# A change to a kernel

A Trainium2 kernel in Tile. Each change is traced through the code before it is run; then its result is given, and at the end why.

## The inputs

From the reference program:

~~~python
kernel_name = 'mk_xattn_ffn_d2_seqx_r4_06b957'
~~~

The reference program's inputs, by name, type and shape:

~~~text
x: float32 [4, 512, 512]
fside_BxS2xS2_0: float32 [4, 512, 512]
ctx_1024: float32 [4, 512, 256]
L0_ffn_lut: float32 [16]
L0_ffn_gate_idx: int32 [1376, 512]
L0_ffn_up_idx: int32 [1376, 512]
L0_ffn_down_idx: int32 [512, 1376]
L1_xattn_in_proj_w: float32 [512, 256]
L1_xattn_conv_w: float32 [512, 1, 4]
L1_xattn_conv_b: float32 [512]
L1_xattn_x_proj_w: float32 [48, 512]
L1_xattn_dt_proj_w: float32 [512, 16]
L1_xattn_dt_proj_b: float32 [512]
L1_xattn_A_log: float32 [512, 16]
L1_xattn_D: float32 [512]
L1_ffn_gate_w: float32 [512, 32]
L1_ffn_w_gate: float32 [32, 512, 192]
L1_ffn_w_up: float32 [32, 512, 192]
L1_ffn_w_down: float32 [32, 192, 512]
~~~

## The kernel

This version passes the check below. Parts that the changes do not touch are left out, as marked.

~~~python
# ... lines 1 to 5 stand in the diff
from concourse._compat import with_exitstack
from concourse.masks import make_identity, make_upper_triangular
F32 = mybir.dt.float32
BF16 = mybir.dt.bfloat16
F16 = mybir.dt.float16
I32 = mybir.dt.int32
U32 = mybir.dt.uint32
AF = mybir.ActivationFunctionType
ALU = mybir.AluOpType
AX = mybir.AxisListType
PSUM = bass.MemoryType.PSUM
DRAM = bass.MemoryType.DRAM
P = 128
NB = 4
S = 512
HID = 512
NT = NB * S // P
TPB = S // P
KH = HID // P
DC = 256
INTER = 1376
NLUT = 16
NIC = -(-INTER // P)
NST = 16
RANK = 16
NE = 32
# ... lines 32 to 40 stand in the diff
MAGIC = 12582912.0
class Kernel:
    def __init__(self, tc, t):
        self.tc, self.nc, self.t = tc, tc.nc, t
    def constants(self, ctx):
        nc, tc = self.nc, self.tc
        self.const = ctx.enter_context(tc.tile_pool(name="const", bufs=1))
        self.small = ctx.enter_context(tc.tile_pool(name="small", bufs=2))
        self.dram = ctx.enter_context(tc.tile_pool(name="dram", bufs=1, space=DRAM))
        c = self.const
        self.ident = c.tile([P, P], F32, name="ident")
        make_identity(nc, self.ident)
        self.identb = c.tile([P, P], BF16, name="identb")
        nc.vector.tensor_copy(self.identb, self.ident)
        self.magic = c.tile([P, 1], F32, name="magic")
        nc.vector.memset(self.magic, MAGIC)
        self.half = c.tile([P, 4], F32, name="half")
        nc.vector.memset(self.half, 0.5)
        self.mhalf = c.tile([P, 4], F32, name="mhalf")
        nc.vector.memset(self.mhalf, -0.5)
        self.x = c.tile([P, NT, HID], F32, name="x")
    def banks(self, ctx, **bufs):
        self.bufs = bufs
        self.ps = ctx.enter_context(self.tc.tile_pool(name="ps", bufs=2, space=PSUM))
    def bank(self, tag, name, dtype=F32):
        return self.ps.tile([P, 512], dtype, tag=tag, name=name, bufs=self.bufs[tag])
    def layernorm(self, dst, src, n):
# ... lines 68 to 74 left out
        nc.vector.tensor_scalar(rs, mv[:, :, 1], LN_EPS, None, ALU.add)
        nc.gpsimd.tensor_tensor(rs, rs, self.mhalf[:, :n], ALU.pow)
        for i in range(n):
            nc.vector.tensor_scalar(
                dst[:, i, :], src[:, i, :], mv[:, i, 0:1], rs[:, i : i + 1], ALU.subtract, ALU.mult
            )
    def column_absmax(self, rows, n, width, name):
        nc = self.nc
        am = self.small.tile([P, KH], F32, tag=f"am_{name}", name=f"am_{name}")
        for k in range(width // P):
            pt = self.bank("t", "pt_am")
            for i in range(n):
                nc.tensor.transpose(pt[:, i * P : (i + 1) * P], rows[:, i, k * P : (k + 1) * P], self.ident)
            nc.vector.tensor_reduce(am[:, k : k + 1], pt[:, : n * P], AX.X, ALU.max, apply_absolute_value=True)
        return am
    def smoothing(self, am_x, am_w, nk):
# ... lines 91 to 95 left out
        nc.vector.scalar_tensor_tensor(s[:, :nk], am_x[:, :nk], Q_EPS, inv[:, :nk], ALU.max, ALU.mult)
# ... lines 97 to 100 left out
    def along_free(self, col, nk, name):
        pt = self.bank("t", f"pt_{name}")
        for k in range(nk):
            self.nc.tensor.matmul(
                pt[:, k * P : (k + 1) * P],
                lhsT=col[:, k : k + 1].to_broadcast([P, P]),
                rhs=self.ident,
# ... lines 108 to 110 left out
        return pt
    def quantize(self, pool, rows, n, width, col, name):
        nc = self.nc
        nk = width // P
        bc = self.along_free(col, nk, f"col_{name}")
        nc.vector.tensor_tensor(
            rows, rows, bc[:, :width].unsqueeze(1).to_broadcast([P, n, width]), ALU.mult
# ... lines 118 to 120 left out
        nc.vector.tensor_reduce(sc, rows, AX.X, ALU.max, apply_absolute_value=True)
        nc.vector.tensor_scalar(sc, sc, Q_EPS, 1.0 / QMAX, ALU.max, ALU.mult)
        nc.vector.reciprocal(iv, sc)
        for i in range(n):
            nc.scalar.activation(
                rows[:, i, :], rows[:, i, :], AF.Identity, bias=self.magic, scale=iv[:, i : i + 1]
            )
        q = pool.tile([P, n, width], BF16, tag="q", name=f"q_{name}")
        nc.vector.tensor_scalar(q, rows, MAGIC, None, ALU.subtract)
        qT = pool.tile([P, nk, n * P], BF16, tag=f"qT_{name}", name=f"qT_{name}", bufs=1)
        for k in range(nk):
            pt = self.bank("t", "pt_q", BF16)
            for i in range(n):
                nc.tensor.transpose(pt[:, i * P : (i + 1) * P], q[:, i, k * P : (k + 1) * P], self.identb)
            nc.scalar.copy(qT[:, k, :], pt[:, : n * P])
        return qT, sc
    def scales_row(self, pool, sc, name):
        row = pool.tile([P, TPB * P], F32, tag="sc_row", name=f"row_{name}", bufs=1)
        self.nc.scalar.copy(row, self.along_free(sc, TPB, name))
        return row
    def smooth_quant(self, ap, b):
# ... lines 142 to 144 left out
        w = ap.tile([P, TPB, HID], F32, tag="w", name="w", bufs=1)
        nc.sync.dma_start(out=w, in_=t["fside"][b].rearrange("(i p) d -> p i d", p=P))
        dw = ap.tile([P, TPB, DC], F32, tag="dw", name="dw")
        nc.sync.dma_start(out=dw, in_=t["ctx"][b].rearrange("(i p) d -> p i d", p=P))
        yield
        xn = ap.tile([P, TPB, HID], F32, tag="xn", name="xn", bufs=1)
        self.layernorm(xn, xb, TPB)
        am_x = self.column_absmax(xn, TPB, HID, "x")
        yield
        am_w = self.column_absmax(w, TPB, HID, "w")
        am_d = self.column_absmax(dw, TPB, DC, "d")
        yield
        s, inv = self.smoothing(am_x, am_w, KH)
        xT, x_sc = self.quantize(ap, xn, TPB, HID, inv, "x")
        yield
        wT, w_sc = self.quantize(ap, w, TPB, HID, s, "w")
        yield
        w_row = self.scales_row(ap, w_sc, "w")
        a = ap.tile([P, TPB, DC], F32, tag="a", name="a", bufs=1)
        for i in range(TPB):
            ph = self.bank("m", "ph")
            for k in range(KH):
                nc.tensor.matmul(
                    ph, lhsT=xT[:, k, i * P : (i + 1) * P], rhs=wT[:, k, :], start=k == 0, stop=k == KH - 1
                )
            h = ap.tile([P, HID], F32, tag="h", name="h")
            nc.vector.scalar_tensor_tensor(h, ph, x_sc[:, i : i + 1], w_row, ALU.mult, ALU.mult)
            nc.scalar.activation(a[:, i, :], h[:, :DC], AF.Silu)
            nc.vector.tensor_tensor(a[:, i, :], a[:, i, :], h[:, DC:], ALU.mult)
            yield
# ... lines 175 to 177 left out
        yield
        dT, d_sc = self.quantize(ap, dw, TPB, DC, s, "d")
        yield
        d_row = self.scales_row(ap, d_sc, "d")
        for i in range(TPB):
            po = self.bank("m", "po")
            for k in range(DC // P):
                nc.tensor.matmul(
                    po, lhsT=aT[:, k, i * P : (i + 1) * P], rhs=dT[:, k, :], start=k == 0, stop=k == DC // P - 1
# ... lines 187 to 191 left out
    def lut_tables(self, c, wp):
# ... lines 193 to 195 left out
        self.wd = wp.tile([P, NIC, HID], F32, name="wd")
# ... lines 197 to 199 left out
        nc.gpsimd.iota(pi, pattern=[[0, 2]], base=0, channel_multiplier=1)
# ... lines 201 to 217 left out
        nc.gpsimd.iota(ci, pattern=[[1, 32]], base=0, channel_multiplier=0)
        cf = c.tile([P, 32], F32, name="lut_cf")
        nc.vector.tensor_copy(cf, ci)
        part = c.tile([P, 4], BF16, name="lut_part")
        parts = c.tile([P, 3, 4], F32, name="lut_parts")
# ... lines 223 to 236 left out
        for k in range(NIC):
            rows = min(P, INTER - k * P)
            jobs.append((self.wd[:rows, k, :], "down_idx", k * P, rows, 0, HID, HID))
        self.jobs = []
        for i, job in enumerate(jobs):
            _, name, r0, rows, a, n, _ = job
# ... lines 243 to 247 left out
    def lut_weights(self, pool, jobs):
        nc = self.nc
        for sc, (dst, _, _, rows, a, n, step) in jobs:
# ... lines 251 to 256 left out
            pt = [self.bank("yd"[i], f"pw{i}") for i in range(n // step)]
            for g in range(4):
                oh = pool.tile([P, 4 * INTER // 2], BF16, tag="oh", name="oh")
# ... lines 260 to 276 left out
    def lut_ffn(self, bp, b):
        nc = self.nc
        W = 2 * P
        for hb in range(TPB // 2):
            xb = self.x[:, b * TPB + 2 * hb : b * TPB + 2 * hb + 2, :]
            xn = bp.tile([P, 2, HID], F32, tag="xn", name="xn", bufs=1)
            self.layernorm(xn, xb, 2)
            xT = bp.tile([P, KH, W], F32, tag="xT", name="xT", bufs=1)
            for k in range(0, KH, 2):
                pt = self.bank("t", "pt_x")
                for kk in range(2):
                    for i in range(2):
                        nc.tensor.transpose(
                            pt[:, kk * W + i * P : kk * W + (i + 1) * P],
                            xn[:, i, (k + kk) * P : (k + kk + 1) * P],
                            self.ident,
                        )
                nc.scalar.copy(xT[:, k : k + 2, :], pt.rearrange("p (k w) -> p k w", k=2))
            yield
            h = bp.tile([P, NIC, W], F32, tag="h", name="h", bufs=1)
            for c in range(NIC):
                m = min(P, INTER - c * P)
                pg = self.bank("m", "pgu")
                for j, w in enumerate((self.wg, self.wu)):
                    for k in range(KH):
                        nc.tensor.matmul(
                            pg[:m, j * W : (j + 1) * W],
                            lhsT=w[:, k, c * P : c * P + m],
                            rhs=xT[:, k, :],
# ... lines 306 to 308 left out
                g = bp.tile([P, W], F32, tag="g", name="g")
                nc.scalar.activation(g[:m, :], pg[:m, :W], AF.Tanh, scale=0.5)
                nc.vector.scalar_tensor_tensor(g[:m, :], g[:m, :], 1.0, pg[:m, :W], ALU.add, ALU.mult)
                nc.vector.scalar_tensor_tensor(h[:m, c, :], g[:m, :], 0.5, pg[:m, W:], ALU.mult, ALU.mult)
                yield
            for i in range(2):
                po = self.bank("t", "po_f")
                for c in range(NIC):
                    m = min(P, INTER - c * P)
                    nc.tensor.matmul(
                        po,
                        lhsT=h[:m, c, i * P : (i + 1) * P],
                        rhs=self.wd[:m, c, :],
                        start=c == 0,
                        stop=c == NIC - 1,
                    )
                nc.vector.tensor_tensor(xb[:, i, :], xb[:, i, :], po, ALU.add)
                yield
    def scan_weights(self, mp):
        nc, t = self.nc, self.t
        self.in_w = mp.tile([P, DC // P, HID], F32, name="in_w", bufs=1)
        nc.sync.dma_start(out=self.in_w, in_=t["in_w"].rearrange("(k p) e -> p k e", p=P))
        self.xp_w = mp.tile([P, KH, RANK + 2 * NST], F32, name="xp_w", bufs=1)
        nc.sync.dma_start(out=self.xp_w, in_=t["xp_w"].rearrange("(k p) e -> p k e", p=P))
        self.dt_w = mp.tile([RANK, HID], F32, name="dt_w", bufs=1)
        nc.sync.dma_start(out=self.dt_w, in_=t["dt_w"])
        self.conv_w = mp.tile([P, KH, 4], F32, name="conv_w", bufs=1)
        nc.sync.dma_start(out=self.conv_w, in_=t["conv_w"])
        self.vecs = mp.tile([P, 3, KH], F32, name="vecs", bufs=1)
        for i, v in enumerate(("conv_b", "dt_b", "D")):
            nc.sync.dma_start(out=self.vecs[:, i, :], in_=t[v])
        nc.vector.tensor_scalar(self.conv_w, self.conv_w, 0.5, None, ALU.mult)
        nc.vector.tensor_scalar(self.vecs[:, 0, :], self.vecs[:, 0, :], 0.5, None, ALU.mult)
        self.A = mp.tile([P, KH, NST], F32, name="A", bufs=1)
        nc.sync.dma_start(out=self.A, in_=t["A_log"])
        nc.scalar.activation(self.A, self.A, AF.Exp)
        nc.vector.tensor_scalar(self.A, self.A, -1.0, None, ALU.mult)
        self.xdbl = self.dram.tile([NB, 3, NST, S], F32, name="xdbl")
    def scan(self, mp, b):
        nc, t = self.nc, self.t
        conv_b, dt_b, skip = (self.vecs[:, i, :] for i in range(3))
        cT = mp.tile([P, DC // P, S], F32, tag="sz", name="cT", bufs=1)
        nc.sync.dma_start(out=cT, in_=t["ctxT"][b].rearrange("(k p) l -> p k l", p=P))
        u = mp.tile([P, KH, S], F32, tag="u", name="u", bufs=1)
        for e in range(KH):
            pi = self.bank("d", "pi")
# ... lines 355 to 358 left out
            xin = mp.tile([P, S + 3], F32, tag="dBu", name="xin", bufs=3)
            nc.gpsimd.memset(xin[:, :3], 0.0)
            nc.scalar.copy(xin[:, 3:], pi)
            acc = mp.tile([P, S], F32, tag="sc", name="acc", bufs=3)
            nc.scalar.activation(
                acc, pi, AF.Identity, bias=conv_b[:, e : e + 1], scale=self.conv_w[:, e, 3:4]
            )
            for j in (2, 1, 0):
                nc.vector.scalar_tensor_tensor(
                    acc, xin[:, j : j + S], self.conv_w[:, e, j : j + 1], acc, ALU.mult, ALU.add
                )
            nc.scalar.activation(u[:, e, :], acc, AF.Tanh)
            nc.vector.scalar_tensor_tensor(u[:, e, :], u[:, e, :], 1.0, acc, ALU.add, ALU.mult)
            yield
        px = self.bank("d", "px")
        nx = RANK + 2 * NST
        for e in range(KH):
            nc.tensor.matmul(px[:nx, :], lhsT=self.xp_w[:, e, :], rhs=u[:, e, :], start=e == 0, stop=e == KH - 1)
        xd = mp.tile([nx, S], F32, tag="xd", name="xd", bufs=1)
        nc.scalar.copy(xd, px[:nx, :])
        nc.sync.dma_start(out=self.xdbl[b].rearrange("g n l -> (g n) l"), in_=xd)
        dt = mp.tile([P, KH, S], F32, tag="dt", name="dt", bufs=1)
        dtu = mp.tile([P, KH, S], F32, tag="dtu", name="dtu", bufs=1)
        lost = mp.tile([P, KH, S], F32, tag="sz", name="lost", bufs=1)
        for e in range(KH):
            pd = self.bank("d", "pd")
# ... lines 385 to 388 left out
            nc.vector.tensor_scalar(dt[:, e, :], pd, dt_b[:, e : e + 1], 0.0, ALU.add, ALU.max)
        nc.scalar.activation(dtu, dtu, AF.Exp, scale=-1.0)
        nc.vector.tensor_scalar(lost, dtu, 1.0, -1.0, ALU.add, ALU.add)
        nc.vector.tensor_tensor(lost, dtu, lost, ALU.subtract)
        nc.scalar.activation(dtu, dtu, AF.Ln, bias=1.0)
        nc.vector.tensor_tensor(dtu, dtu, lost, ALU.add)
        nc.vector.tensor_tensor(dt, dt, dtu, ALU.add)
        nc.gpsimd.tensor_tensor(dtu, dt, u, ALU.mult)
        yield
        py = [None] * KH
        width = self.bufs["y"]
        for e0 in range(0, KH, width):
            for e in range(e0, e0 + width):
                py[e] = self.bank("y", f"py{e}")
            for n in range(NST):
                bc = mp.tile([P, 2, S], F32, tag="bc", name="bc", bufs=3)
                nc.sync.dma_start(out=bc, in_=self.xdbl[b, 1:3, n, :].partition_broadcast(P))
                for e in range(e0, e0 + width):
                    st = self.bank("d", "st")
                    nc.scalar.activation(st, dt[:, e, :], AF.Exp, scale=self.A[:, e, n : n + 1])
                    dBu = mp.tile([P, S], F32, tag="dBu", name="dBu", bufs=3)
                    nc.gpsimd.tensor_tensor(dBu, dtu[:, e, :], bc[:, 0, :], ALU.mult)
                    nc.vector.tensor_tensor_scan(st, st, dBu, 0.0, ALU.mult, ALU.add)
                    sc = mp.tile([P, S], F32, tag="sc", name="sc", bufs=3)
                    nc.vector.tensor_tensor(sc, st, bc[:, 1, :], ALU.mult)
                    nc.tensor.matmul(py[e], lhsT=self.ident, rhs=sc, start=n == 0, stop=n == NST - 1)
                    yield
            for e in range(e0, e0 + width):
                nc.vector.scalar_tensor_tensor(
                    u[:, e, :], u[:, e, :], skip[:, e : e + 1], py[e], ALU.mult, ALU.add
                )
        self.scanned = u
    def gate(self, mp, b):
        nc = self.nc
        xb = self.x[:, b * TPB : (b + 1) * TPB, :]
        sz = mp.tile([P, TPB, HID], F32, tag="sz", name="sz", bufs=1)
        self.layernorm(sz, xb, TPB)
        th = mp.tile([P, KH, S], F32, tag="dt", name="th", bufs=1)
        nc.scalar.activation(th, sz, AF.Tanh, scale=0.5)
        nc.vector.scalar_tensor_tensor(sz, th, 1.0, sz, ALU.add, ALU.mult)
        for e in range(KH):
            y = self.scanned[:, e, :]
            nc.vector.scalar_tensor_tensor(y, sz[:, e, :], 0.5, y, ALU.mult, ALU.mult)
            pt = self.bank("d", "pt_y")
            for i in range(TPB):
# ... lines 434 to 445 stand in the diff
        self.ones = c.tile([P, P], BF16, name="ones", bufs=1)
        nc.vector.memset(self.ones, 1.0)
        def iota(n, step, base, mult, name):
            i = c.tile([P, n], I32, name=f"{name}_i", bufs=1)
            nc.gpsimd.iota(i, pattern=[[step, n]], base=base, channel_multiplier=mult)
            f = c.tile([P, n], F32, name=name, bufs=1)
# ... lines 452 to 488 stand in the diff
            xT = rp.tile([P, KH * P], F32, tag="xT", name="xT_r", bufs=1)
            nc.scalar.copy(xT, pt)
            for k in range(KH):
                nc.tensor.matmul(
                    pl[:, i * NE : (i + 1) * NE],
                    lhsT=xT[:, k * P : (k + 1) * P],
                    rhs=self.gate_w[:, k, :],
                    start=k == 0,
                    stop=k == KH - 1,
                )
            yield
        def tl(shape, dtype, name):
            return rp.tile(shape, dtype, tag=name, name=name, bufs=1)
        G = TPB * NE
        pr = tl([P, TPB, NE], F32, "pr")
        m = tl([P, TPB], F32, "mx")
        logits = pl[:, :G].rearrange("p (i e) -> p i e", i=TPB)
        nc.vector.tensor_reduce(m, logits, AX.X, ALU.max)
        nc.vector.tensor_tensor(pr, logits, m.unsqueeze(2).to_broadcast([P, TPB, NE]), ALU.subtract)
        nc.scalar.activation(pr, pr, AF.Exp)
# ... lines 509 to 515 stand in the diff
            nc.vector.max_index(sel[:, i, :], top[:, i, :], pr[:, i, :])
        nc.vector.tensor_reduce(m, top, AX.X, ALU.add)
        nc.vector.reciprocal(m, m)
# ... lines 519 to 542 stand in the diff
            nc.tensor.matmul(pp[:, i * NE : (i + 1) * NE], lhsT=self.ones, rhs=seen, start=False, stop=True)
            nc.vector.tensor_tensor(seen, seen, mask[:, i, :], ALU.add)
        oh4 = oh.rearrange("p (i k) e -> p i k e", i=TPB)
        pos = pp[:, :G].rearrange("p (i e) -> p i e", i=TPB)
        nc.vector.tensor_tensor(oh4, oh4, pos.unsqueeze(2).to_broadcast([P, TPB, TOPK, NE]), ALU.mult)
# ... lines 548 to 705 stand in the diff
def weave(*streams):
    streams = [[0, n, g] for g, n in streams]
    while streams:
        s = min(streams, key=lambda s: s[0] / s[1])
        s[0] += 1
        if next(s[2], StopIteration) is StopIteration:
            streams.remove(s)
@with_exitstack
# ... lines 714 to 719 stand in the diff
        bp = ffn.enter_context(tc.tile_pool(name="bp", bufs=2, side="right"))
        first = k.lut_ffn(bp, 0)
        with tc.tile_pool(name="ap", bufs=2) as ap, tc.tile_pool(name="lp", bufs=2) as lp:
            k.lut_tables(wp, wp)
            sq = [k.smooth_quant(ap, b) for b in range(NB)]
            half = 2 * KH
            weave((sq[0], 18), (k.lut_weights(lp, k.jobs[:half]), 4 * half))
            weave((sq[1], 18), (k.lut_weights(lp, k.jobs[half : 2 * half]), 4 * half), (islice(first, 6), 7))
# ... lines 728 to 759 stand in the diff
        return v.reshape(KH, P, *v.shape[1:]).swapaxes(0, 1)
    a = {
        "x": i["x"],
        "fside": i["fside_BxS2xS2_0"],
        "ctx": i["ctx_1024"],
        "ctxT": i["ctx_1024"].transpose(0, 2, 1),
        "lut": i["L0_ffn_lut"],
        "gate_idx": i["L0_ffn_gate_idx"].T,
        "up_idx": i["L0_ffn_up_idx"].T,
        "down_idx": i["L0_ffn_down_idx"].T,
        "in_w": i["L1_xattn_in_proj_w"].T,
        "conv_w": col(i["L1_xattn_conv_w"][:, 0, :]),
        "conv_b": col(i["L1_xattn_conv_b"]),
        "xp_w": i["L1_xattn_x_proj_w"].T,
        "dt_w": i["L1_xattn_dt_proj_w"].T,
        "dt_b": col(i["L1_xattn_dt_proj_b"]),
        "A_log": col(i["L1_xattn_A_log"]),
        "D": col(i["L1_xattn_D"]),
        "gate_w": i["L1_ffn_gate_w"],
# ... lines 779 to 783 left out
def kernel(**inputs):
    import concourse.bacc as bacc
    from concourse.bass_utils import run_bass_kernel_spmd
    nc = bacc.Bacc("TRN2", target_bir_lowering=False, num_devices=1)
    arrays = _layouts(inputs)
    t = {
        n: nc.dram_tensor(f"in_{n}", a.shape, mybir.dt.from_np(a.dtype), kind="ExternalInput").ap()
        for n, a in arrays.items()
    }
    t["out"] = nc.dram_tensor("out_0", (NB, S, HID), F32, kind="ExternalOutput").ap()
# ... lines 794 to 797 left out
~~~

## The check

Each version is built for the chip and then run in the instruction-level simulator with its race detector on. The run must end, and the outputs must be finite and agree with the reference within bounds. A version can fail by a data race, a semaphore race, a deadlock, NaN or inf, wrong values, a read of memory that it has not written, or a refusal by the build. The simulator fills memory that was never written with NaN and refuses most reads of bytes that still belong to an earlier tile. Tile gives a tile its slot at its first write; tiles of one tag take their slots in the order in which the code first writes them, while other ready work may be reordered; a deadlock over slots is found when the kernel is built.

## Change 1, to the kernel above

~~~diff
--- before.py
+++ after.py
@@ -1,5 +1,5 @@
 from contextlib import ExitStack
-from itertools import islice
+from itertools import chain, islice
 import concourse.bass as bass
 import concourse.tile as tile
 from concourse import mybir
@@ -32,9 +32,11 @@
 TOPK = 8
 EI = 192
 CAP = 2 * (NB * S * TOPK // NE)
-SB = CAP // P
-GROUPS = (((0, 1, 2), 448), ((3,), 192))
-CHAINS = 4
+SLOTS = 576
+EARLY = 12
+ROOM = (448, 192)
+CHAINS = 8
+ROW = HID + NE
 LN_EPS = 1e-5
 Q_EPS = 1e-6
 QMAX = 127.0
@@ -434,12 +436,13 @@
                 nc.tensor.transpose(pt[:, i * P : (i + 1) * P], y[:, i * P : (i + 1) * P], self.ident)
             xe = xb[:, :, e * P : (e + 1) * P]
             nc.vector.tensor_tensor(xe, xe, pt.rearrange("p (i d) -> p i d", i=TPB), ALU.add)
+            yield
     def routing_constants(self, rp):
         nc, t = self.nc, self.t
         c = rp
         self.gate_w = c.tile([P, KH, NE], F32, name="gate_w", bufs=1)
         nc.sync.dma_start(out=self.gate_w, in_=t["gate_w"].rearrange("(k p) e -> p k e", p=P))
-        tri = c.tile([P, P], F32, tag="xn", name="tri", bufs=1)
+        tri = c.tile([P, P], F32, tag="xn", name="tri", bufs=2)
         make_upper_triangular(nc, tri, 1.0, diag=False)
         self.tri = c.tile([P, P], BF16, name="trib", bufs=1)
         nc.vector.tensor_copy(self.tri, tri)
@@ -452,37 +455,53 @@
             nc.vector.tensor_copy(f, i)
             return f
         self.i_e = iota(NE, 1, 0, 0, "i_e")
-        self.i_tok = iota(NT, P, 0, 1, "i_tok")
-        self.seen = [c.tile([P, NE], BF16, name=f"seen{g}", bufs=1) for g in range(3)]
+        self.i_tok = iota(NT, P, 1, 1, "i_tok")
+        row = iota(1, 0, 0, 1, "i_row")
+        self.chosen = c.tile([P, NT, TOPK], F32, name="chosen", bufs=1)
+        self.xln = [
+            self.dram.tile([n * S + 1, ROW], F32, name=f"xln{g}") for g, n in enumerate((NB - 1, NB))
+        ]
+        zero = c.tile([P, 2 * HID], F32, tag="oh", name="zero", bufs=1)
+        nc.vector.memset(zero, 0.0)
+        for xln in self.xln:
+            nc.sync.dma_start(out=xln[0:1, :], in_=zero[0:1, :ROW])
+        self.sums = [self.dram.tile([NB * S + 2 * P, HID], F32, name=f"sums{i}") for i in range(2)]
+        self.kept = self.dram.tile([NB * S, HID], F32, name="kept")
+        self.spare = c.tile([P, 2], F32, name="spare", bufs=1)
+        nc.vector.tensor_scalar(self.spare[:, 0:1], row, float(NE * SLOTS), None, ALU.add)
+        nc.vector.tensor_scalar(self.spare[:, 1:2], row, float(NE * CAP), None, ALU.add)
+        self.no_row = c.tile([P, 1], F32, name="no_row", bufs=1)
+        nc.vector.tensor_scalar(self.no_row, row, float(NB * S + 1), None, ALU.add)
+        self.tables = [
+            [self.dram.tile([NE * n + P, 1], F32, name=f"table{n}_{g}_{j}") for j in range(chains)]
+            for g, (n, chains) in enumerate(((SLOTS, CHAINS), (SLOTS, CHAINS), (CAP, CHAINS // 2)))
+        ]
+        self.clear(zero, self.tables[0] + self.tables[1], SLOTS)
+        self.more_p = c.tile([P, 1], F32, name="more_p", bufs=1)
+        nc.vector.memset(self.more_p, 0.0)
+        self.seen = [c.tile([P, NE], BF16, name=f"seen{g}", bufs=1) for g in range(2)]
         for seen in self.seen:
             nc.vector.memset(seen, 0.0)
-        self.chosen = c.tile([P, NT, TOPK], F32, name="chosen", bufs=1)
-        self.gates = c.tile([P, NT, TOPK], F32, name="gates", bufs=1)
-        self.slots = c.tile([P, NT, TOPK], I32, name="slots", bufs=1)
-        self.xln = [
-            self.dram.tile([n * S, HID], F32, name=f"xln{g}")
-            for g, n in enumerate((*(len(batches) for batches, _ in GROUPS), NB))
-        ]
-        zero = c.tile([NE, CAP], F32, tag="zero", name="zero", bufs=1)
-        nc.vector.memset(zero, 0.0)
-        self.tables, self.ybuf = [], []
-        for g, n in enumerate((*(n for _, n in GROUPS), CAP)):
-            tables = [self.dram.tile([NE * n, 1], F32, name=f"table{g}_{j}") for j in range(CHAINS)]
-            for table in tables:
-                nc.sync.dma_start(out=table.rearrange("(e n) o -> e (n o)", n=n), in_=zero[:, :n])
-            self.tables.append(tables)
-            self.ybuf.append(self.dram.tile([NE * n, HID], F32, name=f"ybuf{g}"))
+    def clear(self, zero, tables, n):
+        nc = self.nc
+        for table in tables:
+            nc.sync.dma_start(out=table[: NE * n].rearrange("(e n) o -> e (n o)", n=n), in_=zero[:NE, :n])
+        for s in self.sums:
+            nc.sync.dma_start(
+                out=s.rearrange("(a p) d -> p a d", p=P),
+                in_=zero[:, :HID].unsqueeze(1).to_broadcast([P, NT + 2, HID]),
+            )
     def route(self, rp, b):
         nc = self.nc
         t0 = b * TPB
-        group = next(g for g, (batches, _) in enumerate(GROUPS) if b in batches)
-        first = GROUPS[group][0][0] * TPB
         pl = self.bank("t", "pl")
         for i in range(TPB):
-            xn = rp.tile([P, 1, HID], F32, tag="xn", name="xn_r", bufs=1)
+            xn = rp.tile([P, 1, HID], F32, tag="xn", name="xn_r", bufs=2)
             self.layernorm(xn, self.x[:, t0 + i : t0 + i + 1, :], 1)
-            r0 = (t0 - first + i) * P
-            nc.sync.dma_start(out=self.xln[group][r0 : r0 + P, :], in_=xn[:, 0, :])
+            r0 = 1 + (t0 + i) * P
+            for xln in self.xln[b == NB - 1 :]:
+                nc.sync.dma_start(out=xln[r0 : r0 + P, :HID], in_=xn[:, 0, :])
+            nc.sync.dma_start(out=self.kept[r0 - 1 : r0 - 1 + P, :], in_=self.x[:, t0 + i, :])
             pt = self.bank("t", "pt_r")
             for k in range(KH):
                 nc.tensor.transpose(pt[:, k * P : (k + 1) * P], xn[:, 0, k * P : (k + 1) * P], self.ident)
@@ -509,7 +528,7 @@
         nc.vector.tensor_reduce(m, pr, AX.X, ALU.add)
         nc.vector.reciprocal(m, m)
         nc.vector.tensor_tensor(pr, pr, m.unsqueeze(2).to_broadcast([P, TPB, NE]), ALU.mult)
-        top = self.gates[:, t0 : t0 + TPB, :]
+        top = tl([P, TPB, TOPK], F32, "top")
         sel = tl([P, TPB, TOPK], U32, "sel")
         for i in range(TPB):
             nc.vector.max(top[:, i, :], pr[:, i, :])
@@ -519,24 +538,39 @@
         nc.vector.tensor_tensor(top, top, m.unsqueeze(2).to_broadcast([P, TPB, TOPK]), ALU.mult)
         nc.vector.tensor_copy(self.chosen[:, t0 : t0 + TPB, :], sel)
         yield
-        yield from self.place(rp, b, group, GROUPS[group][1], first)
-    def place(self, rp, b, g, n, first):
+        last = b == NB - 1
+        if last:
+            nc.vector.memset(self.seen[0][:, :EARLY], 0.0)
+        oh = self.one_hot(rp, b)
+        w = tl([P, TPB, NE], F32, "pr")
+        ow = tl([P, TPB * TOPK, NE], F32, "ow")
+        nc.vector.tensor_tensor(
+            ow, oh, top.rearrange("p i k -> p (i k)").unsqueeze(2).to_broadcast([P, TPB * TOPK, NE]), ALU.mult
+        )
+        nc.vector.tensor_reduce(w, ow.rearrange("p (i k) e -> p i e k", i=TPB), AX.X, ALU.add)
+        r0 = 1 + t0 * P
+        for xln in self.xln[last:]:
+            nc.sync.dma_start(out=xln[r0 : r0 + S, HID:].rearrange("(i p) e -> p i e", p=P), in_=w)
+        yield from self.place(rp, b, oh, self.seen[0], self.tables[last], SLOTS, (ROOM[last], SLOTS))
+    def one_hot(self, rp, b):
+        oh = rp.tile([P, TPB * TOPK, NE], F32, tag="oh", name="oh", bufs=1)
+        chosen = self.chosen[:, b * TPB : (b + 1) * TPB, :].rearrange("p i k -> p (i k)")
+        self.nc.vector.tensor_tensor(
+            oh,
+            chosen.unsqueeze(2).to_broadcast([P, TPB * TOPK, NE]),
+            self.i_e.unsqueeze(1).to_broadcast([P, TPB * TOPK, NE]),
+            ALU.is_equal,
+        )
+        return oh
+    def place(self, rp, b, oh, seen, tables, n, room):
         nc = self.nc
         t0 = b * TPB
         G = TPB * NE
         def tl(shape, dtype, name):
             return rp.tile(shape, dtype, tag=name, name=name, bufs=1)
         chosen = self.chosen[:, t0 : t0 + TPB, :].rearrange("p i k -> p (i k)")
-        oh = tl([P, TPB * TOPK, NE], F32, "oh")
-        nc.vector.tensor_tensor(
-            oh,
-            chosen.unsqueeze(2).to_broadcast([P, TPB * TOPK, NE]),
-            self.i_e.unsqueeze(1).to_broadcast([P, TPB * TOPK, NE]),
-            ALU.is_equal,
-        )
         mask = tl([P, TPB, NE], BF16, "mask")
         nc.vector.tensor_reduce(mask, oh.rearrange("p (i k) e -> p i e k", i=TPB), AX.X, ALU.max)
-        seen = self.seen[g]
         pp = self.bank("t", "pp")
         for i in range(TPB):
             nc.tensor.matmul(pp[:, i * NE : (i + 1) * NE], lhsT=self.tri, rhs=mask[:, i, :], start=True, stop=False)
@@ -548,158 +582,208 @@
         sl = tl([P, TPB * TOPK], F32, "sl")
         nc.vector.tensor_reduce(sl, oh, AX.X, ALU.add)
         yield
-        if n == CAP:
-            gates = self.gates[:, t0 : t0 + TPB, :].rearrange("p i k -> p (i k)")
-            nc.vector.scalar_tensor_tensor(gates, sl, float(n), gates, ALU.is_lt, ALU.mult)
-        nc.vector.tensor_scalar(sl, sl, float(n - 1), None, ALU.min)
+        over = tl([P, TPB * TOPK], F32, "over")
+        nc.vector.tensor_scalar(
+            over, chosen, float(EARLY), float(room[0] - room[1]), ALU.is_lt, ALU.mult
+        )
+        nc.vector.scalar_tensor_tensor(over, sl, float(-room[1]), over, ALU.add, ALU.is_ge)
+        most = tl([P, 1], F32, "most")
+        nc.vector.tensor_reduce(most, over, AX.X, ALU.max)
+        nc.vector.tensor_tensor(self.more_p, self.more_p, most, ALU.max)
         nc.vector.scalar_tensor_tensor(sl, chosen, float(n), sl, ALU.mult, ALU.add)
-        nc.vector.tensor_copy(self.slots[:, t0 : t0 + TPB, :].rearrange("p i k -> p (i k)"), sl)
+        spare = self.spare[:, int(n == CAP) :][:, 0:1]
+        nc.vector.scalar_tensor_tensor(over, sl, spare, over, ALU.subtract, ALU.mult)
+        nc.vector.tensor_tensor(sl, sl, over, ALU.subtract)
+        to = tl([P, TPB, TOPK], I32, "to")
+        nc.vector.tensor_copy(to.rearrange("p i k -> p (i k)"), sl)
         for i in range(TPB):
             for k in range(TOPK):
                 nc.gpsimd.indirect_dma_start(
-                    out=self.tables[g][k % CHAINS],
-                    out_offset=bass.IndirectOffsetOnAxis(ap=self.slots[:, t0 + i, k : k + 1], axis=0),
-                    in_=self.i_tok[:, t0 - first + i : t0 - first + i + 1],
+                    out=tables[k % len(tables)],
+                    out_offset=bass.IndirectOffsetOnAxis(ap=to[:, i, k : k + 1], axis=0),
+                    in_=self.i_tok[:, t0 + i : t0 + i + 1],
                     in_offset=None,
                 )
             yield
-    def slot_tokens(self, rp, g, n):
-        nc = self.nc
-        nb = -(-n // P)
-        pt = self.bank("t", "pt_s")
-        loaded = []
-        for j, table in enumerate(self.tables[g]):
-            rows = rp.tile([NE, n], F32, tag=("xn", "xT")[j % 2] if n <= HID else "zero", name="rows", bufs=1)
-            nc.sync.dma_start(out=rows, in_=table.rearrange("(e n) o -> e (n o)", n=n))
-            if j == 0:
-                total = rp.tile([NE, n], F32, tag="oh", name="total", bufs=1)
-                nc.vector.tensor_copy(total, rows)
-            else:
-                nc.vector.tensor_tensor(total, total, rows, ALU.add)
+    def table_sum(self, ep, rp, tables, n, e0, e1, m, name):
+        nc = self.nc
+        nb = -(-m // P)
+        ne = e1 - e0
+        pt = self.bank("t", f"pt_{name}")
+        rows = []
+        per = KH * SLOTS // m
+        for a in range(0, len(tables), per):
+            group = tables[a : a + per]
+            r = ep.tile([ne, len(group), m], F32, tag="exT", name=f"rows_{name}")
+            for i, table in enumerate(group):
+                nc.sync.dma_start(
+                    out=r[:, i, :],
+                    in_=table[e0 * n : e1 * n].rearrange("(e n) o -> e (n o)", n=n)[:, :m],
+                )
+                rows.append(r[:, i, :])
         for j in range(nb):
-            m = min(P, n - j * P)
-            nc.tensor.transpose(pt[:m, j * NE : (j + 1) * NE], total[:, j * P : j * P + m], self.ident[:NE, :NE])
-        tokens = rp.tile([P, nb, NE], I32, tag="tokens", name="tokens", bufs=2)
-        for j in range(nb):
-            m = min(P, n - j * P)
-            nc.vector.tensor_copy(tokens[:m, j, :], pt[:m, j * NE : (j + 1) * NE])
-        return tokens
+            w = min(P, m - j * P)
+            for i, r in enumerate(rows):
+                nc.tensor.matmul(
+                    pt[:w, j * ne : (j + 1) * ne],
+                    lhsT=r[:, j * P : j * P + w],
+                    rhs=self.ident[:ne, :ne],
+                    start=i == 0,
+                    stop=i == len(rows) - 1,
+                )
+        return pt[:, : nb * ne].rearrange("p (j e) -> p j e", j=nb)
+    def slot_tokens(self, rp, tok, m, name):
+        nc = self.nc
+        _, nb, ne = tok.shape
+        tokens = rp.tile([P, nb, ne], I32, tag=f"tokens_{name}", name="tokens", bufs=1)
+        to_f = rp.tile([P, nb, ne], F32, tag="rows_f", name="to_f", bufs=1)
+        to = rp.tile([P, nb, ne], I32, tag=f"to_{name}", name="to", bufs=1)
+        for a, z, w in ((0, m // P, P), (m // P, nb, m % P)):
+            if a == z:
+                continue
+            t, f = tok[:w, a:z, :], to_f[:w, a:z, :]
+            nc.vector.tensor_copy(tokens[:w, a:z, :], t)
+            nc.vector.tensor_scalar(f, t, 0.0, self.no_row[:w, :], ALU.is_equal, ALU.mult)
+            nc.vector.tensor_tensor(f, f, t, ALU.add)
+            nc.vector.tensor_copy(to[:w, a:z, :], f)
+        return tokens, to
     def overflow(self, rp):
         nc = self.nc
         pc = self.bank("t", "pc")
-        over = rp.tile([P, NE], F32, tag="over", name="over", bufs=1)
-        for g, (_, n) in enumerate(GROUPS):
-            nc.tensor.matmul(pc[:, g * NE : (g + 1) * NE], lhsT=self.ones, rhs=self.seen[g], start=True, stop=True)
-        for g, (_, n) in enumerate(GROUPS):
-            at = pc[:, g * NE : (g + 1) * NE]
-            if g:
-                nc.vector.scalar_tensor_tensor(over, at, float(n), over, ALU.is_gt, ALU.max)
-            else:
-                nc.vector.tensor_scalar(over, at, float(n), None, ALU.is_gt)
-        most = rp.tile([P, 1], F32, tag="most", name="most", bufs=1)
-        nc.vector.tensor_reduce(most, over, AX.X, ALU.max)
+        flag = rp.tile([P, 1], BF16, tag="flag", name="flag", bufs=1)
+        nc.vector.tensor_copy(flag, self.more_p)
+        nc.tensor.matmul(pc[:, :1], lhsT=self.ones, rhs=flag, start=True, stop=True)
         self.more = rp.tile([P, 1], I32, tag="more", name="more", bufs=1)
-        nc.vector.tensor_copy(self.more, most)
+        nc.vector.tensor_scalar(self.more, pc[:, :1], 0.0, None, ALU.is_gt)
     def expert_buffers(self, ep):
         nc = self.nc
-        self.ed = [ep.tile([P, 2, HID], F32, name=f"ed{i}", bufs=1) for i in range(2)]
-        self.eh = [ep.tile([P, 2, HID], F32, name=f"eh{i}", bufs=1) for i in range(2)]
-        for i in range(2):
-            nc.vector.memset(self.ed[i][: P // 2, 1, :], 0.0)
-            nc.gpsimd.memset(self.eh[i][: P // 2, 1, :], 0.0)
+        self.ed = [ep.tile([P, 2, HID], F32, name=f"ed{i}", bufs=1) for i in range(3)]
+        self.eh = [ep.tile([P, 2, SLOTS], F32, name=f"eh{i}", bufs=1) for i in range(2)]
+        for b in self.ed + self.eh:
+            nc.gpsimd.memset(b[: P // 2, 1, :], 0.0)
         self.turn = 0
-    def expert(self, ep, e, g, tokens, lo, n, r0):
+    def expert(self, ep, e, at, col, n, sums):
         nc, t = self.nc, self.t
         R = EI - P
+        xln, tokens, to, lo = at
         self.turn += 1
         w = ep.tile([P, KH, 2 * EI], F32, tag="egu", name="egu", bufs=3)
         up = t["w_up"][e].rearrange("(k p) i -> p k i", p=P)
         nc.sync.dma_start(out=w[:, :, :EI], in_=t["w_gate"][e].rearrange("(k p) i -> p k i", p=P))
         nc.sync.dma_start(out=w[:, :, EI : 2 * P], in_=up[:, :, P:])
         nc.sync.dma_start(out=w[:, :, 2 * P :], in_=up[:, :, :P])
-        wd = self.ed[self.turn % 2]
+        wd, h = self.ed[self.turn % 3], self.eh[self.turn % 2]
         nc.sync.dma_start(out=wd[:, 0, :], in_=t["w_down"][e, :P, :])
         nc.sync.dma_start(out=wd[P - R :, 1, :], in_=t["w_down"][e, P:, :])
-        xT = ep.tile([P, KH, HID], F32, tag="exT", name="exT")
         blocks = [(b, min(P, n - b)) for b in range(0, n, P)]
+        rows = []
         for j, (b, m) in enumerate(blocks):
-            xg = ep.tile([P, HID], F32, tag="xg", name="xg", bufs=6)
+            xg = ep.tile([P, ROW], F32, tag="xg", name="xg", bufs=10)
             nc.gpsimd.indirect_dma_start(
                 out=xg[:m, :],
                 out_offset=None,
-                in_=self.xln[g],
-                in_offset=bass.IndirectOffsetOnAxis(ap=tokens[:m, lo // P + j, e : e + 1], axis=0),
-            )
+                in_=xln,
+                in_offset=bass.IndirectOffsetOnAxis(ap=tokens[:m, lo + j, col : col + 1], axis=0),
+            )
+            rows.append(xg)
+        yield
+        xT = ep.tile([P, KH, SLOTS], F32, tag="exT", name="exT")
+        gates = ep.tile([P, len(blocks)], F32, tag="gates", name="gates", bufs=3)
+        for j, (xg, (b, m)) in enumerate(zip(rows, blocks)):
             pt = self.bank("t", "pt_g")
             for k in range(KH):
                 nc.tensor.transpose(pt[:, k * m : (k + 1) * m], xg[:m, k * P : (k + 1) * P], self.ident[:m, :m])
-            nc.scalar.copy(xT[:, :, b : b + m], pt[:, : KH * m].rearrange("p (k w) -> p k w", k=KH))
-        yield
-        pg = []
-        for i in range(3):
-            pg.append(self.bank("g", f"pg{i}"))
-            for k in range(KH):
-                nc.tensor.matmul(
-                    pg[i][:, :n],
-                    lhsT=w[:, k, i * P : (i + 1) * P],
-                    rhs=xT[:, k, :n],
-                    start=k == 0,
-                    stop=k == KH - 1,
-                )
-        h = self.eh[self.turn % 2]
-        for dst, gate, up in (
-            (h[:, 0, :n], pg[0][:, :n], pg[2][:, :n]),
-            (h[P - R :, 1, :n], pg[1][:R, :n], pg[1][P - R :, :n]),
-        ):
-            nc.scalar.activation(dst, gate, AF.Tanh, scale=0.5)
-            nc.vector.scalar_tensor_tensor(dst, dst, 1.0, gate, ALU.add, ALU.mult)
-            nc.vector.scalar_tensor_tensor(dst, dst, 0.5, up, ALU.mult, ALU.mult)
+            copy = nc.vector.tensor_copy if j % 2 else nc.scalar.copy
+            copy(xT[:, :, b : b + m], pt[:, : KH * m].rearrange("p (k w) -> p k w", k=KH))
+            nc.scalar.copy(gates[:m, j : j + 1], xg[:m, HID + e : HID + e + 1])
+        yield
+        parts = 1 + (n > HID)
+        hs = n // parts
+        for z in range(0, n, hs):
+            pg = []
+            for i in range(3):
+                pg.append(self.bank("g", f"pg{i}"))
+                for k in range(KH):
+                    nc.tensor.matmul(
+                        pg[i][:, :hs],
+                        lhsT=w[:, k, i * P : (i + 1) * P],
+                        rhs=xT[:, k, z : z + hs],
+                        start=k == 0,
+                        stop=k == KH - 1,
+                    )
+            for dst, gate, up in (
+                (h[:, 0, z : z + hs], pg[0][:, :hs], pg[2][:, :hs]),
+                (h[P - R :, 1, z : z + hs], pg[1][:R, :hs], pg[1][P - R :, :hs]),
+            ):
+                nc.scalar.activation(dst, gate, AF.Tanh, scale=0.5)
+                nc.vector.scalar_tensor_tensor(dst, dst, 1.0, gate, ALU.add, ALU.mult)
+                nc.vector.scalar_tensor_tensor(dst, dst, 0.5, up, ALU.mult, ALU.mult)
         yield
         for j, (b, m) in enumerate(blocks):
             po = self.bank("t", "po_e")
             for k in range(2):
                 nc.tensor.matmul(po[:m, :], lhsT=h[:, k, b : b + m], rhs=wd[:, k, :], start=k == 0, stop=k == 1)
             y = ep.tile([P, HID], F32, tag="ey", name="ey", bufs=4)
-            copy = nc.vector.tensor_copy if j % 2 else nc.scalar.copy
-            copy(y[:m, :], po[:m, :])
-            nc.sync.dma_start(out=self.ybuf[g][r0 + b : r0 + b + m, :], in_=y[:m, :])
-        yield
-    def combine(self, ep, i, ybuf):
-        nc = self.nc
-        o = ep.tile([P, HID], F32, tag="o", name="o", bufs=2)
-        for k in range(TOPK):
-            y = ep.tile([P, HID], F32, tag="yg", name="yg", bufs=5)
+            if j % 2:
+                nc.vector.tensor_scalar(y[:m, :], po[:m, :], gates[:m, j : j + 1], None, ALU.mult)
+            else:
+                nc.scalar.activation(y[:m, :], po[:m, :], AF.Copy, scale=gates[:m, j : j + 1])
             nc.gpsimd.indirect_dma_start(
-                out=y,
-                out_offset=None,
-                in_=ybuf,
-                in_offset=bass.IndirectOffsetOnAxis(ap=self.slots[:, i, k : k + 1], axis=0),
-            )
-            nc.vector.scalar_tensor_tensor(
-                o, y, self.gates[:, i, k : k + 1], o if k else self.x[:, i, :], ALU.mult, ALU.add
-            )
+                out=sums[j % len(sums)],
+                out_offset=bass.IndirectOffsetOnAxis(ap=to[:m, lo + j, col : col + 1], axis=0),
+                in_=y[:m, :],
+                in_offset=None,
+                compute_op=ALU.add,
+            )
+        yield
+    def pipeline(self, experts):
+        experts = list(experts)
+        for e in experts[:2]:
+            next(e)
+        next(experts[0])
+        for i, e in enumerate(experts):
+            if i + 2 < len(experts):
+                next(experts[i + 2])
+            next(e)
             yield
-        nc.sync.dma_start(out=self.t["out"].rearrange("b (i p) d -> p (b i) d", p=P)[:, i, :], in_=o)
-    def experts(self, ep, g, tokens):
-        n = GROUPS[g][1]
-        for e in range(NE):
-            yield from self.expert(ep, e, g, tokens, 0, n, e * n)
-    def combines(self, ep, g):
-        for b in GROUPS[g][0]:
-            for i in range(TPB):
-                yield from self.combine(ep, b * TPB + i, self.ybuf[g])
-    def in_full(self, rp, ep):
-        for g, (batches, _) in enumerate(GROUPS):
-            r0 = batches[0] * S
-            self.nc.sync.dma_start(out=self.xln[2][r0 : r0 + len(batches) * S, :], in_=self.xln[g])
+            if i + 1 < len(experts):
+                next(experts[i + 1])
+            next(e)
+            yield
+    def add_sums(self, tp, i, out):
+        nc = self.nc
+        for a in range(0, NT, 2):
+            s = tp.tile([P, 2, HID], F32, tag="acc", name="acc")
+            r0 = 1 + a * P
+            nc.sync.dma_start(
+                out=s, in_=self.sums[i][r0 : r0 + 2 * P, :].rearrange("(i p) d -> p i d", p=P)
+            )
+            x = self.x[:, a : a + 2, :]
+            nc.vector.tensor_tensor(s if out else x, s, x, ALU.add)
+            if out:
+                nc.sync.dma_start(
+                    out=self.t["out"].rearrange("b (i p) d -> p (b i) d", p=P)[:, a : a + 2, :], in_=s
+                )
+            yield
+    def in_full(self, rp, ep, tp):
+        nc = self.nc
+        zero = rp.tile([P, 2 * HID], F32, tag="oh", name="zero", bufs=1)
+        nc.vector.memset(zero, 0.0)
+        self.clear(zero, self.tables[2], CAP)
+        nc.sync.dma_start(out=self.x, in_=self.kept.rearrange("(i p) d -> p i d", p=P))
         for b in range(NB):
-            run(self.place(rp, b, 2, CAP, 0))
-        tokens = self.slot_tokens(rp, 2, CAP)
-        for e in range(NE):
-            for lo in range(0, CAP, HID):
-                run(self.expert(ep, e, 2, tokens, lo, HID, e * CAP + lo))
-        for i in range(NT):
-            run(self.combine(ep, i, self.ybuf[2]))
+            run(self.place(rp, b, self.one_hot(rp, b), self.seen[1], self.tables[2], CAP, (CAP, CAP)))
+        for e0 in range(0, NE, NE // 2):
+            tok = self.table_sum(ep, rp, self.tables[2], CAP, e0, e0 + NE // 2, CAP, "f")
+            at = self.slot_tokens(rp, tok, CAP, "f")
+            run(
+                self.pipeline(
+                    self.expert(ep, e, (self.xln[1], *at, lo // P), e - e0, HID, self.sums[:1])
+                    for e in range(e0, e0 + NE // 2)
+                    for lo in range(0, CAP, HID)
+                )
+            )
+        run(self.add_sums(tp, 0, True))
 def run(steps):
     for _ in steps:
         pass
@@ -714,6 +798,7 @@
 def tile_kernel(ctx: ExitStack, tc: tile.TileContext, t: dict):
     k = Kernel(tc, t)
     k.constants(ctx)
+    scan = ExitStack()
     with ExitStack() as ffn:
         k.banks(ffn, t=2, m=2, y=2, d=2)
         wp = ffn.enter_context(tc.tile_pool(name="wp", bufs=1, side="right"))
@@ -728,32 +813,63 @@
             weave((sq[2], 18), (k.lut_weights(lp, k.jobs[2 * half :]), 4 * NIC), (islice(first, NIC - 5), NIC - 4))
             weave((sq[3], 18), (first, NIC + 5))
         rp = ctx.enter_context(tc.tile_pool(name="rp", bufs=1))
-        mp = ctx.enter_context(tc.tile_pool(name="mp", bufs=2))
+        mp = scan.enter_context(tc.tile_pool(name="mp", bufs=2))
         k.scan_weights(mp)
         k.routing_constants(rp)
-        for b in range(NB - 1):
-            streams = [(k.scan(mp, b), KH + 1 + KH * NST), (k.lut_ffn(bp, b + 1), (TPB // 2) * (NIC + 3))]
+        steps = (TPB // 2) * (NIC + 3)
+        units = KH + 1 + KH * NST
+        for b in range(NB - 2):
+            streams = [(k.scan(mp, b), units), (k.lut_ffn(bp, b + 1), steps)]
             if b:
                 streams.append((k.route(rp, b - 1), 2 * (TPB + 1 + TPB)))
             weave(*streams)
-            k.gate(mp, b)
-    k.banks(ctx, t=3, g=3, y=1, d=1)
-    ep = ctx.enter_context(tc.tile_pool(name="ep", bufs=2, side="right"))
-    k.expert_buffers(ep)
-    run(k.route(rp, NB - 2))
-    tokens = k.slot_tokens(rp, 0, GROUPS[0][1])
-    def last():
-        yield from k.scan(mp, NB - 1)
-        k.gate(mp, NB - 1)
-        yield from k.route(rp, NB - 1)
-    weave((k.experts(ep, 0, tokens), 3 * NE), (last(), 2 * (KH + 1 + KH * NST + 10)))
-    tokens = k.slot_tokens(rp, 1, GROUPS[1][1])
+            run(k.gate(mp, b))
+        ffn_ = k.lut_ffn(bp, NB - 1)
+        weave(
+            (k.scan(mp, NB - 2), units),
+            (islice(ffn_, steps // 2), steps // 2),
+            (k.route(rp, NB - 3), 2 * (TPB + 1 + TPB)),
+        )
+        weave((chain(k.gate(mp, NB - 2), k.route(rp, NB - 2)), TPB + 2 + 2 * TPB), (ffn_, steps - steps // 2))
+    with scan:
+        k.banks(scan, t=2, g=3, y=1, d=2)
+        ep = ctx.enter_context(tc.tile_pool(name="ep", bufs=2, side="right"))
+        k.expert_buffers(ep)
+        tok = k.table_sum(ep, rp, k.tables[0], SLOTS, 0, EARLY, ROOM[0], "a")
+        at = k.slot_tokens(rp, tok, ROOM[0], "a")
+        tok = k.table_sum(ep, rp, k.tables[0], SLOTS, EARLY, NE, SLOTS, "u")
+        part = rp.tile([P, *tok.shape[1:]], F32, name="part")
+        nc = tc.nc
+        nc.vector.tensor_copy(part[:, : SLOTS // P, :], tok[:, : SLOTS // P, :])
+        nc.vector.tensor_copy(part[: SLOTS % P, SLOTS // P :, :], tok[: SLOTS % P, SLOTS // P :, :])
+        early = k.pipeline(k.expert(ep, e, (k.xln[0], *at, 0), e, ROOM[0], k.sums) for e in range(EARLY))
+        last = chain(k.scan(mp, NB - 1), k.gate(mp, NB - 1), k.route(rp, NB - 1))
+        weave((early, 2 * EARLY), (last, units + 14))
+    k.banks(ctx, t=3, g=5)
+    tp = ctx.enter_context(tc.tile_pool(name="tp", bufs=6))
+    tok = k.table_sum(ep, rp, k.tables[1], SLOTS, EARLY, NE, SLOTS, "u")
+    nc.vector.tensor_tensor(part[:, : SLOTS // P, :], part[:, : SLOTS // P, :], tok[:, : SLOTS // P, :], ALU.add)
+    rest = part[: SLOTS % P, SLOTS // P :, :]
+    nc.vector.tensor_tensor(rest, rest, tok[: SLOTS % P, SLOTS // P :, :], ALU.add)
+    at = k.slot_tokens(rp, part, SLOTS, "u")
+    tok = k.table_sum(ep, rp, k.tables[1], SLOTS, 0, EARLY, ROOM[1], "b")
+    at_b = k.slot_tokens(rp, tok, ROOM[1], "b")
     k.overflow(rp)
-    weave((k.experts(ep, 1, tokens), 3 * NE), (k.combines(ep, 0), 3 * TPB * TOPK))
-    run(k.combines(ep, 1))
-    more = k.nc.values_load(k.more[0:1, 0:1], min_val=0, max_val=1)
+    calls = [(e, at, e - EARLY, SLOTS) for e in range(EARLY, NE)]
+    for e in range(EARLY):
+        calls.insert(2 * e + 1, (e, at_b, e, ROOM[1]))
+    alone = 4
+    both = len(calls) - alone
+    late = k.pipeline(
+        k.expert(ep, e, (k.xln[1], *at, 0), col, n, k.sums if i < both else k.sums[:1])
+        for i, (e, at, col, n) in enumerate(calls)
+    )
+    run(islice(late, 2 * both))
+    weave((late, 2 * alone), (k.add_sums(tp, 1, False), NT // 2))
+    run(k.add_sums(tp, 0, True))
+    more = nc.values_load(k.more[0:1, 0:1], min_val=0, max_val=1)
     with tc.If(more):
-        k.in_full(rp, ep)
+        k.in_full(rp, ep, tp)
 def _layouts(i):
     import numpy as np
     def col(v):
~~~

### Trace

1. Hunks in order.
 - Imports `chain`. The constants become SLOTS=576, EARLY=12, ROOM=(448,192), CHAINS=8, ROW=544.
 - `gate` becomes a generator. `tri` shares tag "xn" with bufs=2.
 - `routing_constants` reshapes the DRAM tiles `xln` and `tables` and adds `sums` and `kept`, plus `zero` in tag "oh", `spare`, `no_row` and `more_p`.
 - `route` and `place` write token rows, weights and tables.
 - `table_sum` and `slot_tokens` read the tables back.
 - `expert` scatters with `compute_op=ALU.add` into `sums`. `pipeline` staggers the experts and `add_sums` adds the result to x.
 - `tile_kernel` changes pools, PSUM banks and order.

2. PSUM banks. The first phase has t2+m2+y2+d2 = 8. The second has t2+g3+y1+d2 = 8 and is entered on `scan`. The third has t3+g5 = 8. `k.banks(scan, ...)` follows the close of `ffn`. In the third phase only "t" and "g" are used: `table_sum`, `overflow` and `place` take "t", while `expert` takes "g" and "t". `in_full` uses the same tags. The count closes.

3. Pool order. `rp` enters ctx, then `mp` enters `scan` inside `ffn`. `wp` and `bp` are on side "right". `ffn` closes its right side and its banks, and `ep` then opens on the right in ctx while `mp` is still open on the left. `with scan:` closes ps and then `mp`. `tp` then opens on the left, above `rp`. Each side stays a stack. `part` is allocated from `rp`, which is still open. `tok` in the second phase is PSUM and is copied to `part` before the phase closes.

4. Do the `Kernel.banks` pools close with live tiles? `tok` for "a" is consumed by `slot_tokens`, and "u" is copied to `part`. In the third phase `tok` is rebound from new banks. Closed.

5. `zero` in tag "oh", bufs=1, is [P,1024] F32 = 4096 B. `oh` is [P,32,32] F32, also 4096 B. `clear` reads `zero` before `route` first writes `oh`, and Tile waits on the release. `zero[:NE,:n]` needs n=576 ≤ 1024, and CAP = 2*(2048*8/32) = 1024 fits exactly. `sums` has 2048+256 = 2304 rows = 18*128, and NT+2 = 18. Shapes match. `zero[0:1,:ROW]` is 544 wide. Closed.

6. Are the tables fully written before they are read? A table has NE*n+P rows and `clear` writes NE*n of them. The spare rows hold dropped tokens and are never read, since `table_sum` reads `table[e0*n:e1*n]`. Closed.

7. Are the `xln` rows written before they are gathered? `xln[0]` has 3*512+1 = 1537 rows, with row 0 zeroed and the rest written in columns :512 and 512: by routes 0..2. `self.xln[b == NB-1:]` is both for b<3 and only `xln[1]` for b=3. The row range 1+(t0+i)*128 runs up to 1536 in `xln[0]`, and up to 2048 of 2049 in `xln[1]`. Weights use r0=1+t0*P with S rows. `i_tok` has base 1, so tokens are 1-based. Closed.

8. `w = tl([P,TPB,NE], F32, "pr")` reuses tag "pr" after `pr`. `pr` is last read by `max_index` and `max`, which come before `w` is first written. `top` is [P,4,8] with its own tag, and `ow` is 4096 B. `m` still has its own slot. Closed.

9. Gate order: `top` is multiplied by 1/sum before `ow` uses it. `oh` is read by `ow` before `place` multiplies it in place. `mask` comes from the unmodified `oh`. Closed.

10. Place arithmetic. `over = (chosen < 12)*(room0-room1)` gives -128 for early experts with (448,576), so over is -128 or 0. Then `(sl + (-576)) >= over` gives sl ≥ 448 for early experts and sl ≥ 576 otherwise. For b=3 with (192,576), the value -384 gives sl ≥ 192. `room[0]-room[1]` is 0 for CAP. The index becomes chosen*n + sl, and `sl - over*(sl - spare)` selects spare = row + NE*n. Values are below 2^24, so they are exact. `self.spare[:, int(n == CAP):][:, 0:1]` picks column 0 or 1. `spare` is a per-partition scalar in `scalar_tensor_tensor`, as `skip` already is. Spare rows are distinct per partition. Closed.

11. Are positions for sl consistent across groups? `seen[0]` counts batches 0–2. At b=3, `memset(self.seen[0][:, :EARLY], 0.0)` restarts the early experts, whose table is `tables[1]`, while the others continue. Late experts in `tables[0]` and `tables[1]` occupy disjoint slots, and the sum in `part` merges them. Early experts take the first ROOM[0] slots of `tables[0]` and ROOM[1] of `tables[1]`. The sum over chains holds one nonzero per slot because each slot is written once. Within one indirect DMA the 128 partitions write distinct slots: one expert assigns distinct positions. The `seen` count is bf16, but as a per-partition count it stays at most 16. Closed.

12. `table_sum` shapes. For "a", m=448, nb=4, ne=12, per = 2304//448 = 5, giving groups of 5 and 3. 5*448 = 2240 ≤ 2304 fits tag "exT", bufs=2. For "u", m=576, per=4, two groups, nb=5, ne=20, so 100 columns. For "f", m=1024, per=2, 4 tables and two groups; nb=8, ne=16. For "b", m=192, per=12, one group of [12,8,192] = 1536 elements. All groups are live at once and never exceed the 2 slots. In matmul, lhsT is [ne,w] and rhs the ident [ne,ne], giving [w,ne]. Output partitions start at 0. The accumulation groups are in sequence, each with all its rows inside one j, so one group's start does not clear another that is open. Closed.

13. Does the fp32 matmul carry token ids exactly? Ids go up to 2048 and are multiplied by 1 and summed with zeros. They survive even limited mantissas in the fp32 path. Sums with zero are exact. Closed.

14. Partly written rows. For m=448, blocks 0–2 are full and block 3 has w=64. `slot_tokens` loops (0,3,128) and (3,4,64), and writes `tokens[:w, a:z]` only. For 576, (0,4,128) and (4,5,64). For 192, (0,1,128) and (1,2,64). For 1024, m%P=0 and a==z, so it skips. The `part` copies follow the same split, and `SLOTS // P :` covers one column. Gathers use tokens[:m, lo+j], with m=64 on the last block. Closed.

15. `slot_tokens`: `tensor_scalar(f, t, 0.0, self.no_row[:w,:], is_equal, mult)` gives row+2049 where the token is 0. `to` is then 2049..2176, inside 2304 rows, and distinct within a DMA. That heeds the rule in the Trainium skill on DMA (Rules for kernel authors) that duplicate scatter indices in one accumulate lose additions. The next `tensor_tensor(f, f, t)` has at most one PSUM input. Tag "rows_f" is shared between shapes and released in order. For `in_full`, "tokens_f" and "to_f" have bufs=1 over two halves. The first half's pipeline is run before the second `slot_tokens`, so order holds. `to` for "a" uses tag "to_a". The tag "to" in `place` is distinct.

16. Are two accumulates into the same `sums` ordered? Different experts hit the same token row. The same DMA page says an accumulate reads its destination and writes it later, so an earlier one must be waited for. Tile tracks WAW/RAW on DRAM tile `sums[j%2]`, so each accumulate waits on the previous one through the tile's access history. The table scatters rely on the same tracking. Splitting by j%2 only cuts the chains. Closed, subject to the tracker treating the indirect output as the whole tile.

17. `add_sums(tp,1,False)` runs while the last 4 experts use `sums[:1]`. Calls 0..27 use both and 28..31 only index 0. `islice(late, 2*both)` = 56 yields, but `pipeline` has already advanced later experts. Expert i's final `next(e)` precedes the yield 2i+2, so expert 27's scatters precede yield 56. Closed. `add_sums(1)` updates x, then `add_sums(0,True)` reads it. The row base is r0=1+a*P, up to 1+14*128+256 = 2049. Closed.

18. `pipeline` against `expert`'s four yields: gather | transpose | gate-up | down. Start: next(0), next(1), then next(0) for its transpose. Each i gathers for i+2, does gate-up(i), transposes i+1, then down(i). Slots: "egu" bufs=3 has i, i+1, i+2. `ed` with 3 buffers is indexed at `wd = self.ed[self.turn % 3]`, and the wd DMA of i+2 is written in order after down(i-1). `xg` bufs=10: i+1 and i+2 hold at most 5+5. Expert i's were released at its transposes. In "exT" bufs=2, i and i+1 are live; "gates" bufs=3. `eh` with turn%2: `h` of i is captured at gather and consumed at down(i) before gate-up(i+2). No slot cycle.

19. PSUM "g" holds three `pg` at bufs 3 or 5. For n=576, hs=288; 448 and 192 are one part. 288 ≤ 512. `pt[:, k*m:(k+1)*m]` is ≤ 512. Mixed widths: `ed` row tile P-R=64: `wd[64:,1,:]` is written and the zeros sit in `[:64]`. `h[64:,1]` likewise. `eh` is SLOTS wide and its zeros cover every column. Reading `pg[1][P-R:]` with dst at 64 matches the passing code's operands: the second SBUF-PSUM form has one SBUF and one PSUM input.

20. The accumulate DMA is issued from gpsimd, which the skill requires. `scale=gates[:m, j:j+1]` with AF.Copy: an ACTIVATE takes a [128,1] scale pointer, and the Copy bias is left at its default. `gates` reads column HID+e of the gathered row. Row 0 has zero gate and zero x, so dumped rows are finite.

21. Weave: `weave((early,24),(last,units+14))` runs `last` over `scan`, `gate` and `route`. `scan` uses "d" (2) and "y" (width 1, since self.bufs is rebound). `gate` uses "d". `route` holds `pl` in "t" (bufs=2) across yields while also taking `pt_r`. Meanwhile `expert` takes "t" for `pt_g` and `po_e` in between. `pl` is first written by the first matmul of i=0, after `pt_r` of i=0. With two slots, `pl` holds one and all other "t" tiles rotate through the other, each finished within its step. Tags are first written in code order. With pool rotation by free slot the other slot suffices; phase one had the same bufs t=2 with `lut_ffn`. `po_f` there is complete in a step too. The same holds for `pp` in `place`, which ends within one step. `tok` "a" then "u": "u" is written after "a" is read. No cycle.

22. `gate` for b=2 is now woven with the second half of `ffn_` for batch 3, which touches x of batch 3 only; `gate` takes "sz"/"dt" of `mp`. `gate` needs `self.scanned`, set by the preceding weave's end. In that weave the scan is listed with route(NB-3=1). `last` evaluates `k.gate(mp, NB-1)` lazily as a generator, so `self.scanned` is read after the scan. x of batch 1 is final by `gate(1)`. Closed.

23. `kept` holds x at route time. Route b runs after gate b. `in_full` reloads it, places into `seen[1]` and `tables[2]` and reclears `sums`. `more_p` is changed again there, harmlessly. `self.turn` is a Python counter. In `in_full`, `add_sums` reads `sums[0]` alone, matching `sums[:1]`. Is a tile of tag "xn" with bufs=2 shared by `tri`? Released after the `trib` copy.

24. SBUF space in the second phase. `x` takes 16*512*4 = 32768 B. `mp`: sz, u, dt and dtu are 4*8192 = 32768; bc 3*4096 = 12288; dBu and sc about 3*2060+6144; xd 2048; in_w 4096; dt_w 2048; small ones near 1500; about 67 KB if `mp` bufs=2 is overridden by bufs=1, as it is. `ep`: egu 3*6144 = 18432, exT 2*9216 = 18432, ed 12288, eh 9216, xg 10*2176 = 21760, ey 8192; 88320 B. `rp`: gate_w 512, xn 4096, xT 2048, oh 4096, ow 4096, and small tiles near 8 KB; about 23 KB. Total about 33+6+67+88+23 = 217 KB in thousands, against about 208 KiB.

25. That is close, so bytes. `mp`: 32768 (tags sz,u,dt,dtu at 8192) + bc 12288 + dBu 3*2060 = 6180 + sc 6144 + xd 2048 + in_w 4096 + xp_w 4*48*4 = 768 + dt_w 2048 + conv_w 64 + vecs 48 + A 256 = 66708. `ep`: 88320 + gates 60 = 88380. `const`: x 32768 + ident 512 + identb 256 + about 40 = 33576; `small` under 1 KB. `rp`: gate_w 512, xn 4096, trib 256, ones 256, i_e pair 256, i_tok pair 128, row 8, chosen 512, oh 4096, ow 4096, xT 2048, seen 128, pr 512, top, sel, over, sl and to 640, mask 256, tokens and to "a" 384, "u" 800, "b" 192, rows_f 400, part 400, "f" 1024; about 21000. Sum: 66708+88380+33576+1000+21000 = 210664, under about 212,800 by some 2.1 KB. Padding of small tiles to 32 B adds only hundreds of bytes. The left-out constants of `layernorm` are unseen. It fits narrowly.

26. First phase: `rp` and `mp` beside `wp` and `bp`. wg and wu are left out, wd is 22528 B, and the growth in `rp` (about +8 KB against the former tables) cannot be totalled.

27. Forecast. No certain fault was found. The narrow places are SBUF space and the accumulating scatters into `sums`. The latter is the riskiest new access, and is closed by distinct `to` rows from `self.no_row` and by Tile's ordering on one DRAM tile. A pass is expected.

Verdict before the run: it passes the check (chance of passing: 71 in 100).

### Result

The version passed the check. It also gave the right result on a Trainium2 chip.

## Why change 1 passed

A near version deadlocked:

~~~text
DeadlockException: Deadlock detected!
Tile to_15355 (needed by I-15359, InstTensorCopy from kernel.py::645) is waiting for a slot of tag 'to_f' of pool 'rp' (bufs=1); all of that tag's slots are held by to_f_15354.
Tile gates_15793 (needed by I-15800, InstTensorCopy from kernel.py::695) is waiting for a slot of tag 'gates' (without tag= or offset=, a tile's tag is its name) of pool 'ep' (bufs=3); all of that tag's slots are held by gates_15478, gates_15583, gates_15688.
[cut]
~~~

From that version to this one (the hunks that bear on the fault; 8 others are left out):

~~~diff
--- before.py
+++ after.py
@@ -634,5 +637,5 @@
         _, nb, ne = tok.shape
         tokens = rp.tile([P, nb, ne], I32, tag=f"tokens_{name}", name="tokens", bufs=1)
-        to_f = rp.tile([P, nb, ne], F32, tag="to_f", name="to_f", bufs=1)
+        to_f = rp.tile([P, nb, ne], F32, tag="rows_f", name="to_f", bufs=1)
         to = rp.tile([P, nb, ne], I32, tag=f"to_{name}", name="to", bufs=1)
         for a, z, w in ((0, m // P, P), (m // P, nb, m % P)):
~~~

The change could most easily have broken in the tag names inside `slot_tokens`. The third tile there takes `tag=f"to_{name}"`, and `in_full` calls the function with `"f"`, so that tag expands to `to_f`. In the near version the scratch tile carried the literal `tag="to_f"`. In pool `rp`, with `bufs=1`, both tiles then shared one slot.

The order of use makes the cycle certain. `to_f` is written first, and its last reader is `nc.vector.tensor_copy(to[:w, a:z, :], f)`, which is also the first write of `to`. `to` cannot take the slot until `to_f` is released, and `to_f` cannot be released until that copy runs.

The message names exactly this: `to_15355`, needed by a TensorCopy, waits for tag `to_f`, held by `to_f_15354`. The rule comes from the message and the stated tile behaviour: equal tags in one pool share slots, taken at first write.

This version writes `tag="rows_f"` for the scratch tile, so each tile has its own slot. The calls named "a", "u" and "b" never collided, because their tags are `to_a`, `to_u` and `to_b`. The `gates_15793` line is likely a consequence: the full-capacity experts' scatters need `to`. Tile finds the deadlock at build, although the code sits under `tc.If(more)`.

The trace in hindsight. Step 15 came nearest. It names "rows_f" and, for the two halves, "to_f", but never compares that expanded `f"to_{name}"` with the scratch tile's tag. It compares only with the tag "to" in `place`. The pass was therefore reached without stating the risk that counted.

Two steps are false. Step 26 has `rp` grow by about 8 KB, but by the diff it grows by about 2.5 KB: `ow`, the second `xn` slot and the new token tiles come in, while the old `zero`, `gates`, `slots` and `tokens` tiles go out. Step 25 has "rows_f 400", but the "f" call makes the tile 8 × 16 floats, 512 bytes, so its total rises by 112 to 210776. Step 24's "217 KB" total is superseded by step 25.

Step 26 and the `layernorm` part of step 25 rested on left-out lines, and step 16 on an assumed tracker. The pass settles that the build found space and no slot cycle, and that the simulator's check saw no race.

To carry over. When a change builds pool tags from a format string, expand them for every caller and compare them with each literal tag in the same pool. In an SBUF or PSUM pool, a source tile and its destination sharing one `bufs=1` tag deadlock at build.
